# A change to a kernel

A Trainium2 kernel in raw Bass. Each change is traced through the code before it is run; then its result is given, and at the end why.

## The kernel

This version passes the check below. Parts that the changes do not touch are left out, as marked.

~~~python
from contextlib import ExitStack
import concourse.bass as bass
from concourse import mybir
ALU = mybir.AluOpType
ACT = mybir.ActivationFunctionType
AX = mybir.AxisListType
F32 = mybir.dt.float32
F32R = mybir.dt.float32r
BF16 = mybir.dt.bfloat16
I32 = mybir.dt.int32
U32 = mybir.dt.uint32
P = 128
B, S, D = 2, 1024, 256
KD = D // P
# ... lines 15 to 17 left out
CW = CH * P
EPS = 1e-5
L = 77
H1, HD1 = 16, 16
HH = H1 // 2
GH = 4
# ... lines 24 to 36 left out
class Link:
    def __init__(self, eng, sem):
        self.eng, self.sem, self.n, self.reg = eng, sem, 0, 0
    def __call__(self, ins, held=None):
        ins.then_inc(self.sem, 1)
# ... lines 42 to 46 left out
        self.eng.wait_ge(self.sem, count)
# ... lines 48 to 54 left out
def cross_attention(nc, top, t, io):
    with ExitStack() as ctx:
        def sb(name, shape, dt=F32):
            return ctx.enter_context(nc.sbuf_tensor(name, shape, dt))
        def sem(name):
            return top.enter_context(nc.semaphore(name))
        NT = T // B
        W = B * P
        U = B * KD
        HP = P // 2
# ... lines 65 to 78 left out
        kh, kl = sb("a_kh", [P, KD, 2, B, GH, L], F32R), sb("a_kl", [P, KD, 2, B, GH, L], F32R)
# ... lines 80 to 85 left out
        qs = [sb(f"a_qs{i}", [P, 2, KD, W], F32R) for i in range(2)]
        qhi, qlo = sb("a_qhi", [P, KD, W], F32R), sb("a_qlo", [P, KD, W], F32R)
        MOVES = 4 * 16
# ... lines 89 to 95 left out
        names = ("x_first", "x_rest", "w_in", "c_in", "v_in", "warm", "dve", "pool", "var", "rstd_s", "xn_s", "bo_added", "heads_s",
                 "ident_s", "consts", "keep_s", "k_ps", "k_sb", "klT_s", "kh_s", "kl_s", "v_ps", "v_s", "vrep_ps",
                 "vblk_s", "xT_ps", "x_read", "q_ps", "q_hi", "q_lo", "q_in", "s_ps", "sub_done", "exp_done", "rs_s", "pn_s",
                 "pT_ps", "pT_sb", "h_ps", "h_sb", "o_ps")
        (x_first, x_rest, w_in, c_in, v_in, warm, dve, pool_sem, var_ready, rstd_ready, xn_ready, bo_added, heads_ready,
         ident_ready, consts, keep_ready, k_ps, k_sb, klT_ready, kh_ready, kl_ready, v_ps, v_ready, vrep_ps,
         vblk_ready, xT_ps, x_read, q_ps, q_hi, q_lo, q_in, s_ps, sub_done, exp_done, rs_ready, pn_ready,
         pT_ps, pT_sb, h_ps, h_sb, o_ps) = (sem("a_" + n) for n in names)
# ... lines 104 to 108 left out
        def upto(eng, s, i, per, c):
            if not isinstance(i, int) or per * i + c > 0:
                eng.wait_ge(s, i * per + c)
# ... lines 112 to 117 left out
        def _(sp):
# ... lines 119 to 124 left out
            sp.dma_start(wo[:], io["xa_wo"]).then_inc(w_in, 16)
            sp.dma_start(bo[:], io["xa_bo"]).then_inc(w_in, 16)
            low_half, high_half = slice(0, HP), slice(HP, P)
            for n in range(NT):
                to = qs[n % 2]
                sp.wait_ge(q_lo, n + 1)
                if n >= 2:
                    sp.wait_ge(s_ps, U * (n - 1))
                sp.dma_start(to[low_half, 0].bitcast(F32), qhi[low_half].bitcast(F32)).then_inc(q_in, 16)
                sp.dma_start(to[high_half, 1].bitcast(F32), qhi[high_half].bitcast(F32)).then_inc(q_in, 16)
                sp.dma_start(to[high_half, 0].bitcast(F32), qlo[low_half].bitcast(F32)).then_inc(q_in, 16)
                sp.dma_start(to[low_half, 1].bitcast(F32), qlo[high_half].bitcast(F32)).then_inc(q_in, 16)
        @block.scalar
        def _(act):
# ... lines 139 to 145 left out
            act.dma_start(wq[:], io["xa_wq"]).then_inc(w_in, 16)
            act.dma_start(bq[:], io["xa_bq"]).then_inc(w_in, 16)
# ... lines 148 to 150 left out
            def query_high(i, n):
                upto(act, q_ps, i, 2, n + 1)
                upto(act, q_in, i, 2 * MOVES, MOVES * n)
# ... lines 154 to 172 left out
            act.wait_ge(w_in, 64)
# ... lines 174 to 197 left out
        def _(pool):
# ... lines 199 to 233 left out
            for m, a in ((0, 0), (0, 1), (1, 0)):
                pool.tensor_tensor(kl[:, m, a], klT[:, m, a].unsqueeze(2).to_broadcast([P, B, GH, L]), kmask[:],
                                   ALU.mult).then_inc(kl_ready, 1)
            pool.wait_ge(w_in, 64)
# ... lines 238 to 255 left out
        def _(vec):
# ... lines 257 to 310 left out
            vec.tensor_tensor(v_sb[:], psT[0:L, 0, :].rearrange("p (b d) -> p b d", b=B),
                              bv[0:L].unsqueeze(1).to_broadcast([L, B, D]), ALU.add).then_inc(v_ready, 1)
# ... lines 313 to 316 left out
            for src, dst, m, a in ((khT, kh, 0, 0), (khT, kh, 0, 1), (khT, kh, 1, 0), (khT, kh, 1, 1), (klT, kl, 1, 1)):
# ... lines 318 to 333 left out
            def body(i):
# ... lines 335 to 337 left out
                for g in range(2 * U):
# ... lines 339 to 341 left out
                    upto(vec, s_ps, i, 2 * U, g + 1)
# ... lines 343 to 386 left out
        def _(pe):
# ... lines 388 to 437 left out
            pe.wait_ge(w_in, 64)
            query(0, 0)
            pe.wait_ge(consts, 1)
            pe.wait_ge(v_ready, 1)
# ... lines 442 to 451 left out
            def body(i):
                for g in range(2 * U):
# ... lines 454 to 459 left out
                    if u == 0:
                        upto(pe, q_in, i, 2 * MOVES, MOVES * (c + 1))
                    upto(pe, sub_done, i, 2 * U, g - 1)
                    for a in range(2):
                        pe.matmul(psS[m][:, a, 0:GH * L], fill[:], drop[:, b], start=True, stop=False)
                        for part in (kh, kl):
                            ins = pe.matmul(psS[m][:, a, 0:GH * L], qs[c][:, a, m, b * P:(b + 1) * P],
                                            part[:, m, a, b], start=False, stop=(part is kl))
                    ins.then_inc(s_ps, 1)
# ... lines 469 to 502 left out
def gate_and_project(nc, top, t, io):
    with ExitStack() as ctx:
        def sb(name, shape, dt=F32):
            return ctx.enter_context(nc.sbuf_tensor(name, shape, dt))
        def sem(name):
            return top.enter_context(nc.semaphore(name))
        x_all, ident, xnT, v_all = t["x_all"], t["ident"], t["xnT"], t["v_all"]
        whead, bqk, bv = t["whead"], t["bqk"], t["bv"]
        NI = B * NA
        head_col = sb("g_head_col", [1, NI], I32)
        bo = sb("g_bo", [P, D])
        bqk_all, bv_all = sb("g_bqk_all", [P, H2]), sb("g_bv_all", [P, H2])
        one, onehot = sb("g_one", [1, P]), sb("g_onehot", [1, NI, H2])
        bsel = sb("g_bsel", [P, 2, NI, H2])
# ... lines 517 to 528 left out
        col = sb("g_col", [1, NI])
# ... lines 530 to 533 left out
        w_in, dve, pool_sem = sem("g_w_in"), sem("g_dve"), sem("g_pool")
        consts, half_ready, rstd_ready, xn_ready = (sem(f"g_{n}") for n in ("consts", "half_s", "rstd_s", "xn_s"))
        xT_ps, xT_sb, mean_ready, logit_ps = (sem(f"g_{n}") for n in ("xT_ps", "xT_sb", "mean_s", "logit"))
        shifted, exp_done, col_ready, v_ps, v_sb = (sem(f"g_{n}") for n in ("shift", "exp", "col_s", "v_ps", "v_sb"))
        vpad, bias_in, bo_in, onehot_ready, onehot_ps, bo_added = (sem(f"g_{n}") for n in (
            "vpad", "bias_in", "bo_in", "onehot_s", "onehot_ps", "bo_added"))
        w_head = t["w_head"] = [sem(f"g_w_head{b}") for b in range(B)]
        block = ctx.enter_context(nc.Block())
        def fetch_heads(eng, par):
            eng.wait_ge(col_ready, 1)
            for i in range(par, NI, 2):
# ... lines 545 to 548 left out
        def _(sp):
            sp.dma_start(wr[:], io["f_wr"]).then_inc(w_in, 16)
            sp.dma_start(br[:], io["f_br"]).then_inc(w_in, 16)
# ... lines 552 to 556 left out
        def _(pool):
# ... lines 558 to 563 left out
            pool.memset(v_all[:, NI], 0.0)
            pool.memset(whead[:, NI:], 0.0)
            pool.memset(bqk[:, NI:], 0.0)
            pool.memset(bv[:, NI:], 0.0)
# ... lines 568 to 594 left out
        def _(vec):
# ... lines 596 to 608 left out
            vec.wait_ge(w_in, 32)
# ... lines 610 to 637 left out
            link(vec.tensor_reduce(col[:].rearrange("p (b s) -> p b s", b=B), pick[:], AX.X, ALU.add))
            vec.tensor_copy(head_col[:], col[:]).then_inc(col_ready, 1)
            vec.tensor_tensor(onehot[:], num[:].unsqueeze(1).to_broadcast([1, NI, H2]),
                              col[:].unsqueeze(2).to_broadcast([1, NI, H2]), ALU.is_equal).then_inc(onehot_ready, 1)
            vec.wait_ge(bias_in, 32)
            vec.wait_ge(vpad, 1)
            vec.wait_ge(onehot_ps, 1)
            for x, every in enumerate((bqk_all, bv_all)):
                ins = vec.tensor_tensor(bsel[:, x], psB[:, 0:NI * H2].rearrange("p (i h) -> p i h", i=NI),
                                        every[:].unsqueeze(1).to_broadcast([P, NI, H2]), ALU.mult)
            link(ins)
            for x, chosen in enumerate((bv, bqk)):
                ins = vec.tensor_reduce(chosen[:, 0:NI], bsel[:, 1 - x], AX.X, ALU.add)
            link(ins)
            vec.tensor_scalar(bqk[0:HD2], bqk[0:HD2], HD2 ** -0.5, None, ALU.mult)
        @block.tensor
        def _(pe):
            with pe.Fori(0, NC // 2) as h:
                for par in range(2):
                    n = h * 2 + par
                    pe.wait_ge(xn_ready, n + 1)
                    pe.wait_ge(xT_sb, h * 2 * KD)
                    for k in range(KD):
                        for j in range(CH):
                            ins = pe.transpose(psX[par][:, k, j * P:(j + 1) * P], xn[:, par, j, k * P:(k + 1) * P],
                                               ident[:])
                    ins.then_inc(xT_ps, 1)
            pe.wait_ge(mean_ready, 1)
            pe.wait_ge(w_in, 32)
            for b in range(B):
                for k in range(KD):
                    ins = pe.matmul(psG[0:1, b * H2:(b + 1) * H2], mean[:, k, b:b + 1], wr[:, k, :],
                                    start=(k == 0), stop=(k == KD - 1))
            ins.then_inc(logit_ps, 1)
            pe.wait_ge(vpad, 1)
            pe.wait_ge(onehot_ready, 1)
            pe.matmul(psB[:, 0:NI * H2], one[:], onehot[:].rearrange("p i h -> p (i h)"), start=True,
                      stop=True).then_inc(onehot_ps, 1)
            pe.wait_ge(w_head[0], 16 * NA)
            for i in range(T // B):
                if i >= 2:
                    pe.wait_ge(v_sb, i - 1)
                for k in range(KD):
                    ins = pe.matmul(psV[i % 2][:, 0:NA * HD2].rearrange("p (s d) -> p s d", s=NA), xnT[:, k, i * P:(i + 1) * P],
                                    whead[:, 0:NA, k, 2 * HD2:3 * HD2],
                                    start=(k == 0), stop=(k == KD - 1))
                ins.then_inc(v_ps, 1)
def gated_attention(nc, top, t, io):
    with ExitStack() as ctx:
        def sb(name, shape, dt=F32):
            return ctx.enter_context(nc.sbuf_tensor(name, shape, dt))
        def sem(name):
            return top.enter_context(nc.semaphore(name))
        x_all, ident, xnT, v_all = t["x_all"], t["ident"], t["xnT"], t["v_all"]
        whead, bqk, bv = t["whead"], t["bqk"], t["bv"]
        NI = B * NA
        NQ = S // P
        KT = S // P
        HK = KT // 2
        QP = 2
        PER = NQ // QP
        NU = NI * NQ
        NG = NU // QP
        LAG = 3
        MOVES = 6 * 16
        hi = [sb(f"h_hi{i}", [P, CW], F32R) for i in range(2)]
        lo = [sb(f"h_lo{i}", [P, CW], F32R) for i in range(2)]
        qs = [sb(f"h_qs{i}", [P, S], F32R) for i in range(2)]
        kh = [sb(f"h_kh{i}", [P, S], F32R) for i in range(2)]
        kl = [sb(f"h_kl{i}", [P, S], F32R) for i in range(2)]
        vs = [sb(f"h_vs{i}", [P, KT, 2, HD2], F32R) for i in range(2)]
        pr = sb("h_p", [P, 4, S])
        nmx, sm, rs = sb("h_nmx", [P, NU]), sb("h_sm", [P, NU]), sb("h_rs", [P, NU])
        pTh = [sb(f"h_pTh{i}", [P, KT, QP * P], F32R) for i in range(2)]
        pTl = [sb(f"h_pTl{i}", [P, KT, QP * P], F32R) for i in range(2)]
        oT = sb("h_oT", [P, NI // 2 * S])
        olo = sb("h_olo", [HD2, 2, QP * P])
        stats, mhalf = sb("h_stats", [P, CH, 6]), sb("h_mhalf", [P, CH])
        wo = sb("h_wo", [P, NA // 2, D])
        psS = [ctx.enter_context(nc.psum_tensor(f"h_psS{m}", [P, S], F32)) for m in range(2)]
        psT = [ctx.enter_context(nc.psum_tensor(f"h_psT{m}", [P, HK, P], F32)) for m in range(2)]
        psP = ctx.enter_context(nc.psum_tensor("h_psP", [P, 512], F32))
        psO = ctx.enter_context(nc.psum_tensor("h_psO", [P, 512], F32))
        names = ("w_in", "scaled", "qk_ps", "qk_hi", "qk_lo", "qk_in", "vh_ready",
                 "v_ready", "s_ps", "max_ready", "exp_done", "rs_ready", "pn_ready", "pT_ps", "pT_hi", "pT_lo",
                 "o_ps", "o_sb", "y_ps", "y_sb", "dve", "var", "half_s",
                 "v_ps", "v_sb", "olo_s")
        (w_in, scaled, qk_ps, qk_hi, qk_lo, qk_in, vh_ready, v_ready, s_ps, max_ready,
         exp_done, rs_ready, pn_ready, pT_ps, pT_hi, pT_lo, o_ps, o_sb, y_ps, y_sb, dve,
         var_ready, half_ready, v_ps, v_sb, olo_ready) = (sem("h_" + n) for n in names)
        def upto(eng, s, count):
            if count > 0:
                eng.wait_ge(s, count)
        block = ctx.enter_context(nc.Block())
        @block.sync
        def _(sp):
            sp.dma_start(wo[:], io["f_wo"]).then_inc(w_in, 16)
            sp.dma_start(t["ctxT"][:], io["ctxT"]).then_inc(t["c_in"], 16)
            sp.dma_start(t["ctxs"][:], io["ctx"]).then_inc(t["c_in"], 16)
            sp.dma_start(t["wr"][:], io["m_wr"]).then_inc(t["c_in"], 16)
            for p in range(2 * NI):
                i, ch = divmod(p, 2)
                cols = slice(ch * CW, (ch + 1) * CW)
                upto(sp, s_ps, NQ * (i - 1))
                sp.wait_ge(qk_lo, p + 1)
                low_half, high_half = slice(0, HD2), slice(HD2, P)
                sp.dma_start(qs[i % 2][low_half, cols].bitcast(F32), hi[ch][low_half].bitcast(F32)).then_inc(qk_in, 16)
                sp.dma_start(kh[i % 2][low_half, cols].bitcast(F32), hi[ch][high_half].bitcast(F32)).then_inc(qk_in, 16)
                sp.dma_start(kh[i % 2][high_half, cols].bitcast(F32), hi[ch][high_half].bitcast(F32)).then_inc(qk_in, 16)
                sp.dma_start(qs[i % 2][high_half, cols].bitcast(F32), lo[ch][low_half].bitcast(F32)).then_inc(qk_in, 16)
                sp.dma_start(kl[i % 2][low_half, cols].bitcast(F32), lo[ch][high_half].bitcast(F32)).then_inc(qk_in, 16)
                sp.dma_start(kl[i % 2][high_half, cols].bitcast(F32), lo[ch][high_half].bitcast(F32)).then_inc(qk_in, 16)
        @block.gpsimd
        def _(pool):
            def scale_q(b):
                pool.wait_ge(t["w_head"][b], 16 * NA)
                w = whead[:, b * NA:(b + 1) * NA, :, 0:HD2].rearrange("p a k c -> p (a k) c")
                pool.tensor_scalar(w, w, HD2 ** -0.5, 0.0, ALU.mult, ALU.add).then_inc(scaled, 1)
            def split_v(i):
                pool.wait_ge(vh_ready, i + 1)
                pool.tensor_tensor(vs[i % 2][:, :, 1, :], v_all[:, i], vs[i % 2][:, :, 0, :],
                                   ALU.subtract).then_inc(v_ready, 1)
            scale_q(0)
            scale_q(1)
            split_v(0)
            for u in range(NU):
                i, q = divmod(u, NQ)
                pool.wait_ge(rs_ready, u + 1)
                pool.tensor_scalar(pr[:, u % 4], pr[:, u % 4], rs[:, u:u + 1], 0.0, ALU.mult,
                                   ALU.add).then_inc(pn_ready, 1)
                if q == 6 and i + 1 < NI:
                    split_v(i + 1)
            pool.memset(mhalf[:], -0.5).then_inc(half_ready, 1)
            pool.wait_ge(half_ready, 1)
            for n in range(NC):
                pool.wait_ge(var_ready, n + 1)
                pool.tensor_tensor(t["rstd"][:, n * CH:(n + 1) * CH], t["rstd"][:, n * CH:(n + 1) * CH], mhalf[:],
                                   ALU.pow)
        @block.scalar
        def _(act):
            def project(p, ps=psP):
                act.wait_ge(qk_ps, p + 1)
                upto(act, qk_in, MOVES * (p - 1))
                act.activation(hi[p % 2][:], ps[:], ACT.Identity, bias=bqk[:, p // 2:p // 2 + 1],
                               scale=1.0).then_inc(qk_hi, 1)
            def split_v(i):
                upto(act, o_ps, PER * (i - 1))
                act.copy(vs[i % 2][:, :, 0, :], v_all[:, i]).then_inc(vh_ready, 1)
            def high(u):
                for hf in range(2):
                    act.wait_ge(pT_ps, 2 * u + hf + 1)
                    upto(act, o_ps, u // QP - 1)
                    act.copy(pTh[u // QP % 2][:, hf * HK:(hf + 1) * HK, u % QP * P:(u % QP + 1) * P],
                             psT[hf][:]).then_inc(pT_hi, 1)
            def output(g):
                act.wait_ge(o_ps, g + 1)
                act.copy(olo[:, g % 2], psO[HD2:P, 0:QP * P]).then_inc(olo_ready, 1)
            project(0)
            project(1, psO)
            for i in range(KT):
                act.wait_ge(v_ps, i + 1)
                act.copy(v_all[:, NA:2 * NA, i, :],
                         psT[i % 2][:, 0:2].rearrange("p a (s d) -> p (a s) d", d=HD2)).then_inc(v_sb, 1)
                if i == 0:
                    split_v(0)
            for u in range(NU):
                i, q = divmod(u, NQ)
                if u >= LAG:
                    high(u - LAG)
                act.wait_ge(max_ready, u + 1)
                upto(act, pT_ps, 2 * (u - 3))
                act.activation(pr[:, u % 4], psS[u % 2][:], ACT.Exp, bias=nmx[:, u:u + 1], scale=1.0,
# ... lines 810 to 817 stand in the diff
            output(NG - 3)
            high(NU - 2)
            high(NU - 1)
            output(NG - 2)
            output(NG - 1)
        @block.vector
        def _(vec):
            link = Link(vec, dve)
            def project(p, ps=psP):
                vec.wait_ge(qk_hi, p + 1)
                vec.scalar_tensor_tensor(lo[p % 2][:], ps[:], bqk[:, p // 2:p // 2 + 1], hi[p % 2][:],
                                         ALU.add, ALU.subtract).then_inc(qk_lo, 1)
            def low(u):
                for hf in range(2):
                    vec.wait_ge(pT_hi, 2 * u + hf + 1)
                    part = (slice(None), slice(hf * HK, (hf + 1) * HK), slice(u % QP * P, (u % QP + 1) * P))
                    vec.tensor_tensor(pTl[u // QP % 2][part], psT[hf][:], pTh[u // QP % 2][part],
                                      ALU.subtract).then_inc(pT_lo, 1)
            def output(g):
                vec.wait_ge(olo_ready, g + 1)
                i, r = divmod(g, PER)
                half = slice(i % 2 * HD2, (i % 2 + 1) * HD2)
                at = i // 2 * S + r * QP * P
                vec.scalar_tensor_tensor(oT[half, at:at + QP * P], psO[0:HD2, 0:QP * P], bv[0:HD2, i:i + 1],
                                         olo[:, g % 2], ALU.add, ALU.add).then_inc(o_sb, 1)
            def invert(u):
                vec.wait_ge(exp_done, u + 1)
                vec.reciprocal(rs[:, u:u + 1], sm[:, u:u + 1]).then_inc(rs_ready, 1)
            project(0)
            project(1, psO)
            for u in range(NU):
                i, q = divmod(u, NQ)
                vec.wait_ge(s_ps, u + 1)
                vec.tensor_reduce(nmx[:, u:u + 1], psS[u % 2][:], AX.X, ALU.max, negate=True).then_inc(max_ready, 1)
                if u >= 1:
# ... lines 853 to 860 stand in the diff
            low(NU - 3)
            output(NG - 3)
            low(NU - 2)
            low(NU - 1)
            output(NG - 2)
            output(NG - 1)
            for r in range(T // 2):
                vec.wait_ge(y_ps, r + 1)
                xc = x_all[:, 2 * r:2 * r + 2, 0:D]
                vec.tensor_tensor(xc, (psP, psO)[r % 2][:].rearrange("p (a d) -> p a d", a=2), xc,
                                  ALU.add).then_inc(y_sb, 1)
                if r % 2 == 1:
                    n = r // 2
                    vec.wait_ge(y_sb, r + 1)
                    link(layernorm_stats(vec, link, [x_all[:, n * CH + j, 0:D] for j in range(CH)], stats,
                                         t["mv"][:, n * CH:(n + 1) * CH]))
                    vec.tensor_scalar(t["rstd"][:, n * CH:(n + 1) * CH], t["mv"][:, n * CH:(n + 1) * CH, 1], EPS,
                                      None, ALU.add).then_inc(var_ready, 1)
        @block.tensor
        def _(pe):
            def project(p, piece, ps=psP):
                i, ch = divmod(p, 2)
                hf, k = divmod(piece, KD)
                if piece == 0:
                    pe.wait_ge(scaled, i // NA + 1)
                    if ps is psP:
                        upto(pe, qk_lo, p)
                cols, at = slice(hf * CW // 2, (hf + 1) * CW // 2), i // NA * S + ch * CW
                ins = pe.matmul(ps[:, cols], whead[:, i, k, 0:2 * HD2], xnT[:, k, at + cols.start:at + cols.stop],
                                start=(k == 0), stop=(k == KD - 1))
                if piece == 2 * KD - 1:
                    ins.then_inc(qk_ps, 1)
            def transposes(u):
                for hf in range(2):
                    pe.wait_ge(pn_ready, u + 1)
                    upto(pe, pT_lo, 2 * u + hf - 1)
                    for k in range(HK):
                        ins = pe.transpose(psT[hf][:, k], pr[:, u % 4, (hf * HK + k) * P:(hf * HK + k + 1) * P], ident[:])
                    ins.then_inc(pT_ps, 1)
            def values(g, hf):
                i = g // PER
                if hf == 0:
                    pe.wait_ge(pT_lo, 2 * QP * (g + 1))
                    pe.wait_ge(v_ready, i + 1)
                    upto(pe, o_sb, g)
                for k in range(hf * HK, (hf + 1) * HK):
                    for part in (pTh, pTl):
                        ins = pe.matmul(psO[:, 0:QP * P], vs[i % 2][:, k], part[g % 2][:, k],
                                        start=(k == 0 and part is pTh), stop=(k == KT - 1 and part is pTl))
                if hf == 1:
                    ins.then_inc(o_ps, 1)
            for p, ps in ((0, psP), (1, psO)):
                for piece in range(2 * KD):
                    project(p, piece, ps)
            pe.wait_ge(t["w_head"][1], 16 * NA)
            for i in range(KT):
                if i >= 2:
                    pe.wait_ge(v_sb, i - 1)
                for k in range(KD):
                    ins = pe.matmul(psT[i % 2][:, 0:2].rearrange("p a (s d) -> p (a s) d", d=HD2),
# ... lines 921 to 926 stand in the diff
                if q == 0:
                    pe.wait_ge(qk_in, 2 * MOVES * (i + 1))
                upto(pe, exp_done, u - 1)
                for hf in range(2):
                    for part in (kh, kl):
# ... lines 932 to 950 stand in the diff
            values(NG - 2, 0)
            transposes(NU - 1)
            values(NG - 2, 1)
            values(NG - 1, 0)
            values(NG - 1, 1)
            pe.wait_ge(w_in, 16)
            pe.wait_ge(o_sb, NG)
            for r in range(T // 2):
                if r >= 2:
                    pe.wait_ge(y_sb, r - 1)
                for j in range(2):
                    b, q = divmod(2 * r + j, NQ)
                    for s in range(NA // 2):
                        ins = pe.matmul((psP, psO)[r % 2][:, j * D:(j + 1) * D],
                                        oT[:, (b * NA // 2 + s) * S + q * P:(b * NA // 2 + s) * S + (q + 1) * P],
                                        wo[:, s, :], start=(s == 0), stop=(s == NA // 2 - 1))
                ins.then_inc(y_ps, 1)
def context_mlp(nc, top, t, io):
    with ExitStack() as ctx:
        def sb(name, shape, dt=F32):
            return ctx.enter_context(nc.sbuf_tensor(name, shape, dt))
        def sem(name):
            return top.enter_context(nc.semaphore(name))
        x_all, ident, table, slot = t["x_all"], t["ident"], t["table"], t["slot"]
        ctxT, ctxs, wr = t["ctxT"], t["ctxs"], t["wr"]
        stats = sb("c_stats", [P, 2, CH, 6])
        mv, rstd = t["mv"], t["rstd"]
        mhalf, mv4, rstd4 = sb("c_mhalf", [P, CH]), sb("c_mv4", [P, T, 2]), sb("c_rstd4", [P, T])
        flat = t["xg"][:].rearrange("p g r -> p (g r)")
        xn = flat[:, 0:2 * CH * D].rearrange("p (s j d) -> p s j d", s=2, j=CH)
        xnT = flat[:, 2 * CH * D:2 * (CH * D + KD * CW)].rearrange("p (s k q) -> p s k q", s=2, k=KD)
        sq, inner, th, g = (sb(f"c_{n}", [L, 2, CW]) for n in ("sq", "inner", "th", "g"))
        lg, e, first, oh, rank, base = (sb(f"c_{n}", [P, T, NE]) for n in ("lg", "e", "first", "oh", "rank", "base"))
        scan = sb("c_scan", [P, 2, T, NE])
        best, tot = sb("c_best", [P, T]), sb("c_tot", [P, T])
        low = sb("c_low", [P, T])
        before, ones = sb("c_before", [P, P]), sb("c_ones", [P, P])
        numi, num = sb("c_numi", [P, 32], I32), sb("c_num", [P, 32])
        steps = sb("c_steps", [P, T])
        tok = sb("c_tok", [P, T], I32)
        fits = sb("c_fits", [P, NE, T])
        tiles, ends = sb("c_tiles", [P, NE]), sb("c_ends", [P, 2, NE])
        slotf = sb("c_slotf", [P, T])
        tabf, done_e = sb("c_tabf", [1, TABLE]), sb("c_done_e", [1, TG, NE])
        blank, cleared = sb("c_blank", [P, ROW]), sem("c_cleared")
        w_high, scattered = sem("c_w_high"), sem("c_scattered")
        t["back"] = [sem(f"c_back{i}") for i in range(2)]
        psX = ctx.enter_context(nc.psum_tensor("c_psX", [P, KD, CW], F32))
        psH = [ctx.enter_context(nc.psum_tensor(f"c_psH{i}", [L, CW], F32)) for i in range(2)]
        psO = ctx.enter_context(nc.psum_tensor("c_psO", [P, CH, D], F32))
        psR = ctx.enter_context(nc.psum_tensor("c_psR", [P, T, NE], F32))
        psC = ctx.enter_context(nc.psum_tensor("c_psC", [P, 2, T, NE], F32))
        names = ("dve", "pool", "consts", "var", "rstd_s", "xn_s", "xT_ps", "xT_sb", "h_ps", "sq_s",
                 "inner_s", "th_s", "g_s", "o_ps", "x_done", "r_ps", "shift", "exp", "oh_s", "count_ps", "slot_s")
        (dve, pool_sem, consts, var_ready, rstd_ready, xn_ready, xT_ps, xT_sb, h_ps, sq_ready, inner_ready,
         th_ready, g_ready, o_ps, x_done, r_ps, shifted, exp_done, oh_ready, count_ps, slot_ready) = (
             sem("c_" + n) for n in names)
        def quarter(q):
            return slice(q * WE // NC, (q + 1) * WE // NC)
        block = ctx.enter_context(nc.Block())
        @block.sync
        def _(sp):
            fetch_expert(sp, t, io, 0)
            sp.wait_ge(t["w_in"], 48)
            fetch_expert(sp, t, io, 1)
            sp.wait_ge(cleared, 1)
            sp.dma_start(t["rows"].rearrange("(g p) r -> p g r", p=P),
                         blank[:].unsqueeze(1).to_broadcast([P, TG, ROW])).then_inc(t["rows_cleared"], 16)
            for x in range(2, 4):
                next_expert(sp, t, io, x)
            sp.wait_ge(scattered, 16 * T)
            rows = t["rows"].rearrange("(g p) r -> p g r", p=P)
            sp.dma_start(t["xg"][:, 0:2], rows[:, 0:2]).then_inc(t["back"][0], 16)
            sp.dma_start(t["xg"][:, 2:TG], rows[:, 2:TG]).then_inc(t["back"][1], 16)
        @block.gpsimd
        def _(pool):
            link = Link(pool, pool_sem)
            link(pool.memset(blank[:], 0.0))
            pool.memset(blank[:, D + 3:], float(2 * B * S)).then_inc(cleared, 1)
            pool.memset(mhalf[:], -0.5)
# ... lines 1031 to 1062 left out
        def _(act):
# ... lines 1064 to 1075 left out
            def high(i):
                x, q = divmod(i, NC)
                act.wait_ge(t["w_in"], 48 * (x + 1))
# ... lines 1079 to 1250 left out
def experts(nc, top, t, io):
    with ExitStack() as ctx:
        def sb(name, shape, dt=F32):
            return ctx.enter_context(nc.sbuf_tensor(name, shape, dt))
        def sem(name):
            return top.enter_context(nc.semaphore(name))
# ... lines 1257 to 1270 left out
        (dve, xn_ready, xT_ps, xh_ready, xl_ready, h_ps, h_sb, hT_ps, hh_ready, hl_ready, y_ps, y_sb,
         y_done, tok_ready, out_done, hgone) = (sem("e_" + n) for n in names)
        w_high = [sem(f"e_w_high{i}") for i in range(3)]
        w_in, w1_ready, w_ready, back = t["w_in"], t["w1_ready"], t["w_ready"], t["back"]
        block = ctx.enter_context(nc.Block())
        def upto(eng, s, n, per, c):
            if not isinstance(n, int):
                eng.wait_ge(s, n * per + c)
            elif per * n + c > 0:
                eng.wait_ge(s, per * n + c)
# ... lines 1281 to 1294 left out
        def _(pool):
            most = pool.to_reg(B * S - 1)
            def split(g, e, par):
                landed = pool.to_reg(e * 48 + 96)
                pool.wait_ge(h_ps, 2 * g)
                pool.wait_ge(w_in, landed)
# ... lines 1301 to 1432 left out
def next_expert(sp, t, io, e):
    sp.wait_ge(t["w_in"], 48 * e)
    sp.wait_ge(t["w_ready"], e - 1)
    fetch_expert(sp, t, io, e)
def fetch_expert(sp, t, io, e):
    sp.dma_start(t["wst"][:, e % 2, 0:KD * FF], io["m_w1"][e]).then_inc(t["w_in"], 16)
    sp.dma_start(t["wst"][:, e % 2, KD * FF:WE], io["m_w2"][e]).then_inc(t["w_in"], 16)
    sp.dma_start(t["bias"][:, e % NB * (FF + D):(e % NB + 1) * (FF + D)], io["m_b"][e]).then_inc(t["w_in"], 16)
def program(nc, io):
    with ExitStack() as top:
# ... lines 1443 to 1448 left out
        for name in ("c_in", "w_in", "w1_ready", "w_ready", "w_split", "rows_cleared"):
# ... lines 1450 to 1506 left out
~~~

## The check

Each version is built for the chip and then run in the instruction-level simulator with its race detector on. The run must end, and the outputs must be finite and agree with the reference within bounds. A version can fail by a data race, a semaphore race, a deadlock, NaN or inf, wrong values, a read of memory that it has not written, or a refusal by the build. The simulator fills memory that was never written with NaN and refuses most reads of bytes that still belong to an earlier tile.

## Change 1, to the kernel above

~~~diff
--- before.py
+++ after.py
@@ -810,8 +810,10 @@
                                accum_out=sm[:, u:u + 1]).then_inc(exp_done, 1)
                 if u % 2 == 0 and u >= 6:
                     output((u - 6) // 2)
-                if q in (2, 6) and i + 1 < NI:
-                    project(2 * (i + 1) + q // 4)
+                if u == 0:
+                    project(2)
+                if q in (3, 7) and 2 * i + 3 + q // 7 < 2 * NI:
+                    project(2 * i + 3 + q // 7)
                 if q == 5 and i + 1 < NI:
                     split_v(i + 1)
             high(NU - 3)
@@ -853,8 +855,10 @@
                     invert(u - 1)
                 if u >= LAG:
                     low(u - LAG)
-                if q in (3, 7) and i + 1 < NI:
-                    project(2 * (i + 1) + q // 4)
+                if u == 1:
+                    project(2)
+                if q in (4, 0) and u > 0 and 2 * i + 2 + q // 4 < 2 * NI:
+                    project(2 * i + 2 + q // 4)
                 if u % 2 == 0 and u >= 6:
                     output((u - 6) // 2)
             invert(NU - 1)
@@ -921,6 +925,8 @@
                                     xnT[:, k, S + i * P:S + (i + 1) * P], whead[:, NA:2 * NA, k, 2 * HD2:3 * HD2],
                                     start=(k == 0), stop=(k == KD - 1))
                 ins.then_inc(v_ps, 1)
+            for piece in range(2 * KD):
+                project(2, piece)
             pe.wait_ge(v_sb, KT)
             for u in range(NU):
                 i, q = divmod(u, NQ)
@@ -932,19 +938,21 @@
                         ins = pe.matmul(psS[u % 2][:, hf * CW:(hf + 1) * CW], qs[i % 2][:, q * P:(q + 1) * P],
                                         part[i % 2][:, hf * CW:(hf + 1) * CW], start=(part is kh), stop=(part is kl))
                 ins.then_inc(s_ps, 1)
-                upcoming = 2 * (i + 1) + q // 4 if i + 1 < NI else None
-                if upcoming and q % 4 == 2:
-                    project(upcoming, 3)
+                ahead = 2 * i + 3 + q // 4
+                if ahead >= 2 * NI:
+                    ahead = None
+                if ahead and q % 4 == 3:
+                    project(ahead, 3)
                 if u >= LAG:
                     transposes(u - LAG)
-                if upcoming and q % 4 == 1:
-                    project(upcoming, 1)
+                if ahead and q % 4 == 2:
+                    project(ahead, 1)
                 if u >= 5:
                     values((u - 5) // 2, (u - 5) % 2)
-                if upcoming and q % 4 == 0:
-                    project(upcoming, 0)
-                if upcoming and q % 4 == 1:
-                    project(upcoming, 2)
+                if ahead and q % 4 == 1:
+                    project(ahead, 0)
+                if ahead and q % 4 == 2:
+                    project(ahead, 2)
             transposes(NU - 3)
             values(NG - 3, 1)
             transposes(NU - 2)
~~~

### Trace

1. The diff, hunk by hunk.
 - Scalar: `project(2)` moves to u=0. Later projections go to q=3 and q=7 with p = 2i+3+q//7. This touches `hi`, psP, `qk_ps`, `qk_in` and `qk_hi`.
 - Vector: `project(2)` at u=1, then p = 2i+2+q//4 at q=4 and at q=0 (u>0). This touches `lo`, psP, `qk_hi` and `qk_lo`.
 - Tensor, before the unit loop: four pieces of `project(2, piece)` into psP, guarded by `scaled` and `qk_lo`.
 - Tensor, in the loop: `ahead = 2 * i + 3 + q // 4`, with piece 0 at q%4=1, pieces 1 and 2 at q%4=2 and piece 3 at q%4=3. This touches psP and `qk_ps`.

2. Do the three engines agree on the index? CW is 512, because `cols` for ch in 0, 1 must cover S=1024, so p runs over 2·NI. NI = B·NA, and `NA // 2` pairs heads, so NI is at least 4.
 - Tensor, i=0: q=1..3 gives p=3, and q=5..7 gives p=4.
 - Scalar, i=0: q=3 gives 3+0=3, and q=7 gives 3+1=4.
 - Vector: u=4 gives 2+1=3, and u=8 (i=1, q=0) gives 4+0-0=4.
 - A middle trip, i=1: Tensor p=5 and 6, Scalar 5 and 6, Vector u=12 gives 5 and u=16 gives 6.
 - Last, i=NI-1: Tensor's q=0..3 would be 2NI+1, which is cut. i=NI-2 gives 2NI-1 at q=1..3, and 2NI at q=5..7 is cut. Scalar and Vector cut at the same bound.
 Every p from 2 to 2NI-1 appears once, in order, on each engine.

3. Can the new front `project(2)` overwrite psP early? Piece 0 runs `upto(pe, qk_lo, p)`, which is qk_lo ≥ 2. Vector's `project(0)` and `project(1, psO)` have then finished reading psP and psO, and Scalar's reads precede them through `qk_hi`. `scaled` ≥ 1 covers the weights for i=1, since NA ≥ 2. psP is clear.

4. Does the new order deadlock in the first trips?
 - Scalar's `project(2)` at u=0 needs qk_ps 3, which Tensor gives before the loop.
 - Vector's at u=1 needs qk_hi 3, which follows `exp` of unit 0.
 - Tensor's piece 0 of p=3 at u=1 waits qk_lo 3. Vector needs only s_ps 2, exp_done 1 and qk_hi 3 to reach it.
 - Scalar at u=3 waits qk_ps 4. Tensor issues piece 3 after s_ps 4 and before `transposes(0)`.
 - At u=5 Tensor waits qk_lo 4. Vector's u=4 work first runs `low(1)`, fed by `transposes(1)` at Tensor's u=4 and by Scalar's `high(1)` at u=4.
 - At u=8 Tensor waits `qk_in` 384, whose moves for p=3 need qk_lo 4 only. Vector's `project(4)` comes later, in u=8.
 The chain advances, so no cycle appears.

5. Who protects `hi[p % 2]`? Scalar runs `upto(act, qk_in, MOVES * (p - 1))`, with MOVES = 96. Moves of p-2 read the same `hi` buffer, so the wait must mean that the moves of 0..p-2 have ended.
 Before the change p=2 ran at u=2 and p=3 at u=6. Both came after `max_ready`, hence after Tensor's `pe.wait_ge(qk_in, 192)`. Likewise p=4 (wait 288) ran at u=10, after Tensor had passed 384 for i=1. Each wait was already covered by a full total.

6. Now the same waits after the change.
 - p=2 at u=0: wait 96, after `max_ready` 1, which follows qk_in ≥ 192. Covered.
 - p=3 at u=3: wait 192. Covered by the same line.
 - p=4 at u=7: wait 288. Tensor's 384 wait comes only at u=8, so nothing at u=7 implies more than 192. This wait now has to do real work.

7. What may increment `qk_in` between 192 and 288? The moves of p=2 start after `sp.wait_ge(qk_lo, p + 1)`, qk_lo ≥ 3, reached at Vector's u=1. The moves of p=3 start after qk_lo ≥ 4, reached at Vector's u=4; `upto(sp, s_ps, NQ * (i - 1))` is zero for i=1.
 Does anything make p=3's moves wait for p=2's moves? qk_lo 4 needs qk_hi 4, and Scalar's `project(3)` waits only for qk_in ≥ 192. SP itself does not wait on `qk_in`. So both sets, twelve DMAs and 192 increments, may be in flight together on one semaphore.

8. Does issue order on SP save it? The Trainium skill's DMA page says that completion is not FIFO per issuing engine, and that with two DMAs in flight on one semaphore the later one's early engine completions can fill the earlier count. So `qk_in` ≥ 288 can be met with part of p=2's 96 missing and part of p=3's 96 in its place.
 The wait is therefore ambiguous. Scalar could then write `hi[0]` with p=4 while moves of p=2 still read `hi[0]`. By time alone p=2's moves began several units earlier and have probably landed, so the numbers may well be right, yet no printed line orders them.

9. Does it recur? p=6 at u=15 waits 480, with the moves of p=4 (issued after Vector's u=8) and p=5 (after u=12) both possible. Every even p from 4 up has the fault. Odd p is safe: p=5 at u=11 waits 384, which Tensor met at u=8, before any move of p=4, since qk_lo 5 needs s_ps 9.

10. Remaining places.
 - Tensor's 384 at u=8 cannot be filled by p=4's moves, because Vector's `project(4)` waits for s_ps 9 first.
 - `lo[0]` is written by `project(4)` at u=8, after s_ps 9 and so after 384. That one is ordered.
 - `qs`, `kh` and `kl` of slot 0 are rewritten by p=4 only after s_ps ≥ 8, when unit 7 has finished reading them.
 - The operands are the old ones, and no space is added.

11. Forecast: indexing, PSUM reuse and progress hold. The first fault met is Scalar's wait for 288 at u=7, which increments of two unordered DMA sets can satisfy. The unordered overwrite of `hi[0]` is its consequence, so a semaphore race should be reported ahead of a plain data race. A pass is possible only if the detector judges by the times that actually occurred.

Verdict before the run: it fails with a semaphore race (chance of passing: 12 in 100).

### Result

The version failed with a semaphore race.

~~~text
SemaphoreRace: Activation (I-2459) waits for semaphore $176 h_qk_in >= 288, which can be met by SP (I-2114) (incremented it to 208), SP (I-2115) (incremented it to 224), SP (I-2116) (incremented it to 240), SP (I-2117) (incremented it to 256), SP (I-2118) (incremented it to 272), SP (I-2119) (incremented it to 288) and also by SP (I-2121) (incremented it to 304), SP (I-2122) (incremented it to 320), SP (I-2123) (incremented it to 336), SP (I-2124) (incremented it to 352), SP (I-2125) (incremented it to 368), SP (I-2126) (incremented it to 384): on hardware the wait may pass after either.
~~~

## Trying a fix

Steps 6 to 8 found it: I-2459 is Scalar's `project(4)` wait; I-2114 to I-2119 are the moves of p=2, I-2121 to I-2126 those of p=3. SP must hold each p until `qk_in` reaches `MOVES * p`; that also cures later even p.

~~~diff
--- before.py
+++ after.py
@@ -741,4 +741,5 @@
                 upto(sp, s_ps, NQ * (i - 1))
                 sp.wait_ge(qk_lo, p + 1)
+                upto(sp, qk_in, MOVES * p)
                 low_half, high_half = slice(0, HD2), slice(HD2, P)
                 sp.dma_start(qs[i % 2][low_half, cols].bitcast(F32), hi[ch][low_half].bitcast(F32)).then_inc(qk_in, 16)
~~~

With the new wait, p=3's increments come after SP has seen 288, so they follow every increment that Scalar's wait counts. Only one set of six moves is in flight, and every wait on `qk_in` names a full total. SP waits only for moves it has already issued, so no deadlock cycle is added. `hi[0]` and `lo[0]` are then ordered too. The remaining risk is a hidden fault in the moved projections; the printed waits show none. Chance of passing: 93 in 100.

The patched version passed the check.

The run confirms that, with `upto(sp, qk_in, MOVES * p)`, the check finds no race or deadlock; a chip was not tried. The fault is cured, with more order than needed. "SP must hold each p" is false: the moves of even p were already ordered, p=1 needs no hold, and neither does the last, p=2·NI-1, since no `project` of 2·NI follows. The overlaps of p=0 with p=1, of p=2 with p=3 and of each later pair are given up; the same line mends p=5 and later odd p below 2·NI-1.

## Why change 1 failed

The deciding rule is from the Trainium skill's DMA page: completion is not FIFO per issuing engine, so a later DMA's early increments can fill an earlier one's count. Before the change `project(4)` ran at u=10, behind Tensor's wait for both sets at u=8, and that full total protected `hi[0]`. A chip is exposed too: `hi[0]` could be overwritten under a move. Whether it happens in time is not run.

The trace in hindsight. The forecast was right, and steps 6 to 8 decided it. One small slip: step 7's "waits only for qk_in ≥ 192" omits `act.wait_ge(qk_ps, p + 1)`, which is 4 for p=3; that wait does not order the moves, so the conclusion stands. Step 8's "probably landed" is a guess on timing that the result does not settle. Step 2's bound on NI infers from `NA // 2`, since NA is not printed. Step 9's repeat at p=6 (wait 480) recounts correctly but the message does not name it; in the patched version the moves of p=5 wait for 480 first.

To carry over. When a wait for a count shares its semaphore with a later DMA set, check that the later set's increments are ordered after the wait or after the increments that it counts. When a change moves such a wait, check also which earlier full-count wait used to cover it.
